# A change to a kernel

A Trainium2 kernel in raw Bass. Each change is traced through the code before it is run; then its result is given, and at the end why.

## The inputs

From the reference program:

~~~python
kernel_name = 'mk_conv_preact_d4_conv_nchw16_r4_758e38'
~~~

The reference program's inputs, by name, type and shape:

~~~text
x: float32 [8, 16, 128, 128]
L0_conv_weights: float32 [16, 16, 3, 3]
L0_conv_biases: float32 [16]
L2_conv_weight: float32 [16, 16, 3, 3]
L3_conv_K: float32 [3, 3, 16, 16]
~~~

## The kernel

This version passes the check below. Parts that the changes do not touch are left out, as marked.

~~~python
import concourse.bass as bass
import numpy as np
from concourse import mybir
from contextlib import ExitStack
B, C, H, W = 8, 16, 128, 128
G = 8
GC = C // G
EPS = 1e-5
TAPS = 3
WIN = 8
OUT_ROWS = WIN - TAPS + 1
NBLK = -(-H // OUT_ROWS)
# ... lines 13 to 15 left out
SPLIT_G = [(0, 4), (4, 4), (8, 4), (12, 4), (16, 4), (20, 2)]
NG = len(SPLIT_G)
WN = TAPS * OP
NMAT = 4
ROUNDS = C // (2 * NMAT)
NCHK = C // NMAT
POWERS = 4
APPLIED = 4
# ... lines 24 to 27 left out
K_HOT = K_TAP + TAPS * OUT_ROWS
# ... lines 29 to 33 left out
def shape_constants():
    c = np.zeros((128, K_ALL), np.float32)
    q = np.arange(128)
    row, ch = q // C, q % C
# ... lines 38 to 49 left out
            res[r * C + k, 1, r - 1, k] = 1.0
    c[:, K_RES:K_RES + WN] = res.reshape(128, WN)
# ... lines 52 to 58 stand in the diff
    c[:, K_EDGE + 1] = row != WIN - 1
    c[:, K_EDGE + 2] = row == 0
    c[:, K_EDGE + 3] = row == WIN - 1
    return c
def at(per, b, n=0):
    return b * per + n
def wait(eng, sem, value):
    if isinstance(value, int) and value <= 0:
        return
    eng.wait_ge(sem, value)
def build(nc, x, w0, b0, w2, w3, consts, y, rows_dram):
    f32, f32r = mybir.dt.float32, mybir.dt.float32r
    ALU, ACT, AX = mybir.AluOpType, mybir.ActivationFunctionType, mybir.AxisListType
    ctx = ExitStack()
    with ctx:
        def sb(name, shape, dt=f32):
            return ctx.enter_context(nc.sbuf_tensor(name, shape, dt))
        def pb(name, shape):
            return ctx.enter_context(nc.psum_tensor(name, shape, f32))
        def sem(name):
            return ctx.enter_context(nc.semaphore(name))
# ... lines 80 to 85 left out
        onehot = cst[:, K_HOT:K_HOT + G]
        edge_keep = cst[:, K_EDGE:K_EDGE + 2]
        edge_drop = cst[:, K_EDGE + 2:K_EDGE + 4]
        ones_mean = sb("ones_mean", [128, 128])
        ones_var = sb("ones_var", [128, 128])
# ... lines 91 to 133 left out
        cA, cC = Conv("A", w0), Conv("C", w2)
        cD = Conv("D", w3, cA.d)
        cA1 = Lodger("A1", cA, cC)
        s_pad = sem("pad_C_ready")
        bias = sb("bias", [OP, 1])
        x1 = sb("x1", [H, C, W])
        x2 = sb("x2", [H, C, W])
# ... lines 141 to 146 stand in the diff
        tC = sb("tC", [128, 6, G])
        pick = sb("pick", [128, 2, G])
        RX, RY, RY2, RZ, RZ2, RC, VT = ([sb(f"{n}{s}", [128, NMAT, 128]) for s in range(2)]
# ... lines 150 to 156 left out
        scl = sb("scl", [128, 4, C])
        conv_ps = [pb(f"conv_ps{i}", [128, 4, W]) for i in range(2)]
        R_ps = [pb(f"R_ps{s}", [128, NMAT, 128]) for s in range(2)]
        V_ps = [pb(f"V_ps{s}", [128, NMAT, 128]) for s in range(2)]
        win_ps = pb("win_ps", [128, 512])
# ... lines 162 to 167 stand in the diff
        sC_bn, sC_sum, sC_ve, sC_sd = (sem(f"rows_C_{n}") for n in ("stat", "sum", "var", "sqrt"))
        s_chainB = sem("chain_B")
# ... lines 170 to 181 left out
        s_Rp = sem("R_product")
        s_Vp = sem("V_product")
        s_R = sem("R_ready")
        s_V = sem("V_ready")
        s_U = sem("U_ready")
        s_half = sem("y_plus_y2_ready")
        s_E = sem("z_plus_z2_ready")
        s_C3 = sem("y_y2_z_ready")
# ... lines 190 to 197 left out
        s_tail = [sem(f"last_win_D{p}_loaded") for p in range(3)]
# ... lines 199 to 201 left out
        def windows_of(groups):
            return sum(SPLIT_G[g][1] for g in groups)
# ... lines 204 to 210 stand in the diff
            second = isinstance(b, int) and b == 1
            win = (cA1 if second else cA).win
            by_sp, by_pool = (s_xsp1, s_xpool1) if second else (s_xsp, cA.s_win)
            if second:
                eng.wait_ge(s_zero, 2)
            else:
                wait(eng, cA.s_dl, at(NG, b - 1, g + 1))
            k0, kn = SPLIT_G[g]
# ... lines 219 to 224 left out
        def store_x1(sp, b):
# ... lines 226 to 228 left out
            for g, (k0, kn) in enumerate(SPLIT_G):
                sp.wait_ge(cA.s_out, at(NG, b, g + 1))
                regular = min(kn, NBLK - 1 - k0)
# ... lines 232 to 238 left out
        def load_x1(sp, b):
            wait(sp, s_keep, at(1, b))
            wait(sp, s_U, at(NCHK, b - 1, 2))
            sp.wait_ge(s_x1d, at(16 * n_x1d, b, 16 * n_x1d))
            for c0 in (0, C // 2):
# ... lines 244 to 250 stand in the diff
        def store_x2_edges(sp, b):
            sp.wait_ge(s_x2, at(NCHK, b, NCHK))
            sp.dma_start(rows_dram[0:1, :, :], x2[H - 1:H, :, :]).then_inc(s_xs, 16)
            sp.dma_start(rows_dram[H + 1:H + 2, :, :], x2[0:1, :, :]).then_inc(s_xs, 16)
        def load_x2(sp, b, g):
            if g == 0:
                wait(sp, cC.s_dl, at(NG, b))
                if isinstance(b, int) and b == 0:
                    sp.wait_ge(cA.s_dl, 2 * NG)
                sp.wait_ge(s_xs, at(16 * n_xs, b, 16 * n_xs))
            k0, kn = SPLIT_G[g]
            regular = min(kn, NBLK - 1 - k0)
# ... lines 263 to 269 stand in the diff
            sp.wait_ge(cC.s_out, at(NG, b, NG))
            wait(sp, cD.s_dl, at(NG, b))
            o, w, last = cC.out, cD.win, NBLK - 1
            above = window_row(last) - OUT_ROWS * (last - 1)
            below = OUT_ROWS * last - (LAST_ROW + 1)
            sp.dma_start(w[C:C + OP, :, :], o[:, :, :]).then_inc(cD.s_win, 16)
            sp.dma_start(w[0:C, 1:last, :], o[OP - C:OP, 0:last - 1, :]).then_inc(cD.s_win, 16)
            sp.dma_start(w[0:C, last, :], o[above * C:(above + 1) * C, last - 1, :]).then_inc(cD.s_win, 16)
            sp.dma_start(w[(WIN - 1) * C:, 0:last - 1, :], o[0:C, 1:last, :]).then_inc(cD.s_win, 16)
# ... lines 279 to 282 left out
        def windows_from_windows_last(sp):
            o, w, last = cC.out, cD.win, NBLK - 1
# ... lines 285 to 297 left out
        def store_y(sp, b, groups=range(NG), done=None):
# ... lines 299 to 301 left out
            wait(sp, s_ycol, at(1, b, 1))
            if 0 in groups:
                sp.dma_start(rows(H - 1, H), cC.out[OP - C:OP, NBLK - 1, :]).then_inc(s_yrow, 16)
            for g in groups:
                k0, kn = SPLIT_G[g]
                wait(sp, cD.s_out, at(NG, b, g + 1))
                for k in reversed(range(k0, k0 + kn)):
                    if k < NBLK - 1:
                        sp.dma_start(rows(OUT_ROWS * k, OUT_ROWS * (k + 1)), cD.out[:, k, :]).then_inc(done, 16)
# ... lines 311 to 322 stand in the diff
            def __call__(self, ins):
                self.n += 1
                ins.then_inc(self.s, 1)
                self.eng.wait_ge(self.s, at(self.per, self.b, self.n))
# ... lines 327 to 333 stand in the diff
        def shares(dve, link, c, b, main, last):
            rows, j = (OP, 2) if is_tail(c, b) else (128, 0)
            link(dve.tensor_tensor(col(c, PART, rows=rows), last, share[0:rows, j + 1:j + 2], ALU.mult))
            dve.scalar_tensor_tensor(col(c, SUM, rows=rows), main, share[0:rows, j:j + 1],
                                     col(c, PART, rows=rows), ALU.mult, ALU.add).then_inc(c.s_stat, 1)
        def win_stats_1(dve, c, b, *parts):
            n, last = (n_x3 if c is cD else n_x), NBLK // 3
            tail = is_tail(c, b)
            rows, src = (OP, cC.out) if tail else (128, c.win)
            for part in parts:
                turn = b if c is cD or (isinstance(b, int) and b == 0) else b - 1
                if c is cA1 and part < 2:
                    dve.wait_ge(*((s_xsp1, 16 * n_xs_sp), (s_xpool1, 16 * n))[part])
                elif c is cA and part == 0:
# ... lines 348 to 354 stand in the diff
                if part == 2:
                    link = Chain(dve, c.s_chain, NWIN, b)
                    link(dve.bn_stats(c.bn[0:rows, last, :], src[:, NBLK - 1, :]))
# ... lines 358 to 363 stand in the diff
            link = Chain(dve, c.s_chain, NWIN, b, NWIN_1)
            rows = OP if is_tail(c, b) else 128
            dve.wait_ge(c.s_sum, at(2, b, 1))
# ... lines 367 to 384 left out
            if is_tail(c, b):
                dve.wait_ge(s_first, 1)
                dve.memset(col(c, SPARE), 0.0).then_inc(c.s_fix, 1)
# ... lines 388 to 390 left out
        def last_window(dve, c):
            return dve.tensor_scalar(c.win[:, NBLK - 1, :], c.win[:, NBLK - 1, :], edge_keep[:, 1:2],
                                     col(c, ADD + 1), ALU.mult, ALU.add)
        def win_stats_3(dve, c, b):
            link = Chain(dve, c.s_chain, NWIN, b, NWIN_1 + NWIN_2)
# ... lines 396 to 402 stand in the diff
            if c is not cA1:
                wait(dve, c.s_acc, at(NG, b))
            if c is cC and isinstance(b, int) and b == 0:
# ... lines 406 to 410 left out
        def low_parts(dve, c, b, g):
            k0, kn = SPLIT_G[g]
            dve.wait_ge(c.s_dh, at(NG, b, g + 1))
            dve.scalar_tensor_tensor(c.d[:, 1, k0:k0 + kn, 1:W + 1], c.win[:, k0:k0 + kn, :], col(c, MEAN),
                                     c.d[:, 0, k0:k0 + kn, 1:W + 1].bitcast(f32),
                                     ALU.subtract, ALU.subtract).then_inc(c.s_dl, 1)
        def high_parts(act, c, b, g):
            k0, kn = SPLIT_G[g]
# ... lines 419 to 429 left out
            if g == 0:
                act.wait_ge(c.s_fix, at(1, b, 1))
                if c is not cA1:
                    wait(act, c.s_acc, at(NG, b))
                if c is cC and isinstance(b, int) and b == 0:
# ... lines 435 to 442 stand in the diff
            rows = OP if is_tail(c, b) else 128
            pe.wait_ge(c.s_stat, at(2, b, 1))
            pe.matmul(win_ps[:, 0:1], same_group[0:rows, :], col(c, SUM, rows=rows), start=True, stop=True)\
                .then_inc(c.s_sum, 1)
        def win_var(pe, c, b):
            rows = OP if is_tail(c, b) else 128
# ... lines 449 to 488 stand in the diff
            if g == 0:
                pe.wait_ge(c.s_w, at(1, b, 1))
            pe.wait_ge(c.s_dl, at(NG, b, g + 1))
            if c is cC:
                pe.wait_ge(s_pad, at(NG, b, g + 1))
            if beside and g < 2:
                pe.wait_ge(s_V0, at(NCHK, b + 1, 2 + g + 1))
            elif g >= 2:
                pe.wait_ge(c.s_out, at(NG, b, g - 1))
            elif prev is not None:
                pe.wait_ge(prev[0].s_out, at(NG, prev[1], NG - 1 + g))
            n = 0
            for dx in range(TAPS):
                for wp, dp in ((0, 0), (0, 1), (1, 0)):
                    ins = pe.matmul(conv_ps[g % 2][0:OP, 0:kn, :], c.w[:, wp, dx * OP:(dx + 1) * OP],
                                    c.d[:, dp, k0:k0 + kn, dx:dx + W], start=n == 0, stop=n == 8)
                    n += 1
            ins.then_inc(c.s_acc, 1)
        def conv_out(act, c, b, g):
            k0, kn = SPLIT_G[g]
# ... lines 509 to 535 left out
        per_R = NCHK * POWERS
# ... lines 537 to 539 left out
        def n_R(r, k, s):
            return 2 * POWERS * r + 2 * k + s + 1
# ... lines 542 to 571 left out
        def pe_norms(pe, b, prev, nxt):
            wait(pe, s_x2, at(NCHK, b))
            for ch in range(NCHK):
                if ch == NCHK - 1:
                    pe_gram(pe, b, 0)
                pe.wait_ge(s_DN, at(NCHK, b, ch + 1))
# ... lines 578 to 583 left out
                    ins = pe.transpose(T_ps[ch][:, m, :], DN[:, NMAT * ch + m, :], ident)
# ... lines 585 to 594 stand in the diff
                    pe.wait_ge(s_abs, at(1, b, 1))
                    pe.transpose(row_ps[0:2 * C, 128:256], sums[:, :, :].rearrange("p a c -> p (a c)"), ident)\
# ... lines 597 to 601 left out
        def products(pe, out, lhsT, rhs, done):
            for m in range(NMAT):
                ins = pe.matmul(out[:, m, :], lhsT[:, m, :], rhs[:, m, :], start=True, stop=True)
            ins.then_inc(done, 1)
        def pe_square(pe, b, r):
# ... lines 607 to 616 stand in the diff
                pe.wait_ge(s_R, at(per_R, b, n_R(r, k - 1, s)))
                products(pe, R_ps[s], (RY, RY, RZ)[k - 1][s], (RY, RY2, RZ)[k - 1][s], s_Rp)
        def pe_apply(pe, b, r, j):
            for s in range(2):
                ch = 2 * r + s
                if j == 1:
                    pe.wait_ge(s_R, at(per_R, b, n_R(r, POWERS - 1, s)))
                else:
                    pe.wait_ge((s_E, s_C3)[j - 2], at(NCHK, b, ch + 1))
                pe.wait_ge(s_V, at(per_V, b, n_V(r, j - 1, s)))
                products(pe, V_ps[s], (RZ2, RX, RC)[j - 1][s], V[ch] if j == 1 else VT[s], s_Vp)
# ... lines 628 to 635 stand in the diff
                    pe_gram(pe, i, j + 1)
# ... lines 637 to 670 stand in the diff
                conv_group(pe, cC, i, g, (cD, i - 1))
            win_mean(pe, cD, i)
# ... lines 673 to 675 left out
        def act_sqrt(act, s_ve, s_sd, out, in_, b):
            act.wait_ge(s_ve, at(1, b, 1))
            act.activation(out, in_, ACT.Sqrt).then_inc(s_sd, 1)
        def act_norms(act, b, prev, nxt):
# ... lines 680 to 695 stand in the diff
        def act_U(act, b, ch):
# ... lines 697 to 701 left out
        def act_DN(act, b, ch):
            if ch == 0:
                act.wait_ge(sB_bn, at(2, b, 2))
                wait(act, s_Gr, at(NCHK, b))
            for g in range(ch * NMAT // GC, (ch + 1) * NMAT // GC):
                ins = act.activation(DN[:, GC * g:GC * (g + 1), :], x1[:, GC * g:GC * (g + 1), :], ACT.Identity,
                                     bias=tB[:, 0, g:g + 1], scale=-1.0)
            ins.then_inc(s_DN, 1)
        def win_sqrt(act, c, b):
            act_sqrt(act, c.s_ve, c.s_sd, col(c, SD), col(c, VE), b)
        def keep_x1(act, b):
            wait(act, s_xs, at(16 * n_xs, b))
            c1 = NMAT * NCHK // 2
            act.activation(x2[:, c1:C, :], x1[:, c1:C, :], ACT.Copy).then_inc(s_keep, 1)
        def act_cycle(act, i, prev, nxt, nxt2):
            act_norms(act, i, prev, nxt)
            for k in range(POWERS):
                act_step(act, i, 0, k, 0)
                if k == 0:
                    act_U(act, i, 0)
# ... lines 722 to 761 stand in the diff
                high_parts(act, cC, i, g)
            for g in range(NG):
                conv_out(act, cC, i, g)
            win_sqrt(act, cD, i)
            for g in range(NG):
# ... lines 767 to 775 stand in the diff
                dve.wait_ge(s_DN, at(NCHK, b, ch + 1))
                dve.tensor_reduce(sums[:, 0, NMAT * ch:NMAT * (ch + 1)], DN[:, NMAT * ch:NMAT * (ch + 1), :],
# ... lines 778 to 808 stand in the diff
            if ch >= 2:
                dve.wait_ge(s_Vp, at(per_Vp, b, n_Vp(0, 2, s)))
            for m in range(NMAT):
                ins = dve.scalar_tensor_tensor(RX[s][:, m, :], R_ps[s][:, m, :],
                                               scl[:, 1, NMAT * ch + m:NMAT * ch + m + 1], ident,
                                               ALU.mult, ALU.subtract)
            ins.then_inc(s_R0, 1)
        def dve_step(dve, b, r, j, s):
            ch = 2 * r + s
            dve.wait_ge(s_Vp, at(per_Vp, b, n_Vp(r, j, s)))
            if j == 0:
                dve.wait_ge(s_V0s, at(NCHK, b, ch + 1))
                if ch == 0:
                    dve.wait_ge(s_sc, at(1, b, 1))
                for m in range(NMAT):
                    ins = dve.scalar_tensor_tensor(V[ch][:, m, :], V_ps[s][:, m, :],
                                                   scl[:, 2, NMAT * ch + m:NMAT * ch + m + 1],
                                                   U[ch][:, m, :], ALU.mult, ALU.add)
                ins.then_inc(s_V, 1)
            elif j < APPLIED - 1:
                dve.wait_ge(s_V, at(per_V, b, n_V(r, 0, s)))
                dve.tensor_tensor(VT[s][:, :, :], V_ps[s][:, :, :], V[ch][:, :, :], ALU.add).then_inc(s_V, 1)
            else:
                dve.wait_ge(s_U, at(NCHK, b, ch + 1))
                if ch == 0:
                    wait(dve, s_xs, at(16 * n_xs, b))
# ... lines 835 to 855 stand in the diff
            n = (cA, cC, cD).index(c) * (2 * TAPS - 1) + (2 * dy if dy else 1)
            dve.tensor_tensor(
                tmp if dy else base,
                c.compact[:, dy, :, :].unsqueeze(2).broadcast_to([128, TAPS, OUT_ROWS, C]),
                tap_mask[:, dy, :].unsqueeze(1).unsqueeze(3).broadcast_to([128, TAPS, OUT_ROWS, C]),
                ALU.mult).then_inc(s_toep, 1)
            dve.wait_ge(s_toep, n)
            if dy:
# ... lines 864 to 958 stand in the diff
            for g in range(NG):
# ... lines 960 to 965 left out
        def pool_pads(pool, b, *groups):
            for g in groups:
                k0, kn = SPLIT_G[g]
# ... lines 969 to 972 left out
        def pool_add(pool, b, ch):
# ... lines 974 to 976 left out
            kept = x1 if ch < 2 else x2
# ... lines 978 to 995 stand in the diff
            pool_powers(pool, i, 0)
# ... lines 997 to 1058 left out
        def _(act):
# ... lines 1060 to 1070 left out
            for g in range(3, NG):
                high_parts(act, cA1, 1, g)
# ... lines 1073 to 1092 stand in the diff
            for g in range(NG):
                low_parts(dve, cA1, 1, g)
        @block.vector
        def _(dve):
            for c in (cA, cA1, cD):
                dve.memset(c.win[:, 0, :], 0.0)
                dve.memset(c.win[:, NBLK - 1, :], 0.0).then_inc(s_zero, 1)
            dve.wait_ge(s_cst, 16)
            dve.wait_ge(s_wld, 16)
# ... lines 1102 to 1113 stand in the diff
        def _(pe):
            pe.wait_ge(s_cst, 16)
# ... lines 1116 to 1118 left out
            for g in range(NG):
                conv_group(pe, cA, 0, g, None)
                if g == 2:
                    win_mean(pe, cA1, 1)
                if g == 3:
# ... lines 1124 to 1132 stand in the diff
    import concourse.bacc as bacc
    from concourse.bass_utils import run_bass_kernel_spmd
# ... lines 1135 to 1152 left out
~~~

## The check

Each version is built for the chip and then run in the instruction-level simulator with its race detector on. The run must end, and the outputs must be finite and agree with the reference within bounds. A version can fail by a data race, a semaphore race, a deadlock, NaN or inf, wrong values, a read of memory that it has not written, or a refusal by the build. The simulator fills memory that was never written with NaN and refuses most reads of bytes that still belong to an earlier tile.

## Change 1, to the kernel above

~~~diff
--- before.py
+++ after.py
@@ -52,7 +52,7 @@
     tap = np.zeros((128, TAPS, OUT_ROWS), np.float32)
     for dy in range(TAPS):
         for r in range(OUT_ROWS):
-            tap[(row == r + dy), dy, r] = 1.0
+            tap[(row == r + dy), dy, r] = 2.0
     c[:, K_TAP:K_TAP + TAPS * OUT_ROWS] = tap.reshape(128, -1)
     c[q, K_HOT + ch // GC] = 1.0
     c[:, K_EDGE + 0] = row != 0
@@ -141,6 +141,7 @@
         DN = sb("DN", [H, C, W])
         st = sb("st", [128, G, 6])
         st_C = sb("st_C", [128, G, 6])
+        dev_C = sb("dev_C", [128, 2, G * 2])
         x1_dram = nc.dram_tensor("x1_dram", (H, C, W), f32, kind="Internal").ap()
         dev = sb("dev", [128, 2, G * 2])
         tB = sb("tB", [128, 6, G])
@@ -162,6 +163,7 @@
         row_ps = pb("row_ps", [128, 512])
         s_xsp = sem("x_loaded_by_sp")
         s_xsp1, s_xpool1 = sem("x_1_loaded_by_sp"), sem("x_1_loaded_by_pool")
+        s_first_C = [sem(f"win_C_group_{g}_loaded") for g in range(2)]
         s_x1d = sem("x1_rows_in_dram")
         s_x1 = sem("x1_rows_loaded")
         sB_bn, sB_sum, sB_ve, sB_sd = (sem(f"rows_B_{n}") for n in ("stat", "sum", "var", "sqrt"))
@@ -204,7 +206,7 @@
         n_xs_sp, n_x = windows_of(SP_X), windows_of(POOL_X)
         n_x1d, n_x1 = NG + 1, 2
         n_xs = NCHK + 2
-        n_x2 = NG + 1
+        n_x2 = NG - 1
         n_x3 = 5
         n_y = NBLK
         def load_x(eng, b, g):
@@ -244,7 +246,7 @@
                 sp.dma_start(x1[:, c0:c0 + C // 2, :], x1_dram[:, c0:c0 + C // 2, :]).then_inc(s_x1, 16)
         def store_x2(sp, b, ch):
             if ch == 0:
-                wait(sp, cC.s_win, at(16 * n_x2, b))
+                wait(sp, cC.s_dl, at(NG, b))
             sp.wait_ge(s_x2, at(NCHK, b, ch + 1))
             cs = slice(NMAT * ch, NMAT * (ch + 1))
             sp.dma_start(rows_dram[1:H + 1, cs, :], x2[:, cs, :]).then_inc(s_xs, 16)
@@ -263,7 +265,8 @@
             def windows(first_row, n):
                 return bass.AP(tensor=rows_dram.tensor, offset=rows_dram.offset + first_row * C * W,
                                ap=[[W, WIN * C], [OUT_ROWS * C * W, n], [1, W]])
-            sp.dma_start(cC.win[:, k0:k0 + regular, :], windows(OUT_ROWS * k0, regular)).then_inc(cC.s_win, 16)
+            sp.dma_start(cC.win[:, k0:k0 + regular, :], windows(OUT_ROWS * k0, regular))\
+                .then_inc(s_first_C[g] if g < 2 else cC.s_win, 16)
             if regular < kn:
                 sp.dma_start(cC.win[:, NBLK - 1:NBLK, :], windows(LAST_ROW + 1, 1)).then_inc(cC.s_win, 16)
         def windows_from_windows(sp, b):
@@ -311,12 +314,10 @@
                     else:
                         first = FULL - (LAST_ROW + 1)
                         sp.dma_start(rows(FULL, H - 1), cD.out[first * C:OP - C, k, :]).then_inc(done, 16)
-        def newton(dve, link, inv, ve, sd, t1, t2):
-            link(dve.reciprocal(t1, sd))
-            link(dve.tensor_tensor(t2, t1, t1, ALU.mult))
-            link(dve.tensor_tensor(t2, t2, ve, ALU.mult))
-            link(dve.tensor_scalar(t2, t2, -0.5, 1.5, ALU.mult, ALU.add))
-            link(dve.tensor_tensor(inv, t1, t2, ALU.mult))
+        def half_rsqrt(dve, link, inv, ve, sd, t):
+            link(dve.reciprocal(t, sd))
+            link(dve.scalar_tensor_tensor(t, ve, t, sd, ALU.mult, ALU.add))
+            link(dve.reciprocal(inv, t))
         class Chain:
             def __init__(self, eng, s, per, b, done=0):
                 self.eng, self.s, self.per, self.b, self.n = eng, s, per, b, done
@@ -327,7 +328,7 @@
         MEAN, NEG, VE, SD, T1, T2, INV, OUTB, DEV, ADD, SPARE, PART, SUM = 0, 1, 2, 3, 4, 5, 6, 7, 8, 10, 12, 13, 14
         def col(c, j, n=1, rows=128):
             return c.col[0:rows, j:j + n]
-        NWIN_1, NWIN_2, NWIN_3 = 3, 8, 5
+        NWIN_1, NWIN_2, NWIN_3 = 3, 8, 3
         NWIN = NWIN_1 + NWIN_2 + NWIN_3 + 2
         def is_tail(c, b):
             return c is cD and isinstance(b, int) and b == B - 1
@@ -348,7 +349,7 @@
                     dve.wait_ge(s_xsp, at(16 * n_xs_sp, turn, 16 * n_xs_sp))
                 elif not tail and c is not cA1 and part == (1 if c is cA else 0):
                     dve.wait_ge(c.s_win, at(16 * n, turn, 16 * n))
-                for j in (range(3), range(3, 6), range(6, last))[part]:
+                for j in (range(3), range(3, 6), range(6, last), ())[part]:
                     if tail:
                         dve.wait_ge(cC.s_out, at(NG, b, (3 * j + 2) // SPLIT_G[0][1] + 1))
                     dve.bn_stats(c.bn[0:rows, j, :], src[:, 3 * j:3 * j + 3, :])
@@ -358,6 +359,8 @@
                     dve.memset(col(c, SPARE), 0.0)
                     dve.bn_aggr(c.mv[0:rows, 0, :], c.bn[0:rows, 0:last, :])
                     link(dve.bn_aggr(c.mv[0:rows, 1, :], c.bn[0:rows, last, :]))
+                if part == 3:
+                    link = Chain(dve, c.s_chain, NWIN, b, NWIN_1 - 1)
                     shares(dve, link, c, b, c.mv[0:rows, 0, 0:1], c.mv[0:rows, 1, 0:1])
                     assert link.n == NWIN_1
         def win_stats_2(dve, c, b):
@@ -396,7 +399,7 @@
             dve.wait_ge(c.s_sum, at(2, b, 2))
             dve.tensor_scalar(col(c, VE), win_ps[:, 1:2], EPS, None, ALU.add).then_inc(c.s_ve, 1)
             dve.wait_ge(c.s_sd, at(1, b, 1))
-            newton(dve, link, col(c, INV), col(c, VE), col(c, SD), col(c, T1), col(c, T2))
+            half_rsqrt(dve, link, col(c, INV), col(c, VE), col(c, SD), col(c, T1))
         def win_weights(dve, c, b):
             conv_weights(dve, Chain(dve, c.s_chain, NWIN, b, NWIN - 2), c, b, col(c, INV))
         def conv_weights(dve, link, c, b, inv):
@@ -435,8 +438,10 @@
                     act.wait_ge(cA.s_acc, 2 * NG)
                 if c is cA:
                     wait(act, cD.s_acc, at(NG, b - 2))
-                if c is cC:
-                    act.wait_ge(c.s_win, at(16 * n_x2, b, 16 * n_x2))
+            if c is cC and g < 2:
+                act.wait_ge(s_first_C[g], at(16, b, 16))
+            if c is cC and g == 2:
+                act.wait_ge(c.s_win, at(16 * n_x2, b, 16 * n_x2))
             act.activation(c.d[:, 0, k0:k0 + kn, 1:W + 1], c.win[:, k0:k0 + kn, :], ACT.Identity,
                            bias=col(c, NEG)).then_inc(c.s_dh, 1)
         def win_mean(pe, c, b):
@@ -449,40 +454,38 @@
             pe.wait_ge(c.s_stat, at(2, b, 2))
             pe.matmul(win_ps[:, 1:2], same_group[0:rows, :], col(c, SUM, rows=rows), start=True, stop=True)\
                 .then_inc(c.s_sum, 1)
-        NROW = 4 + 5
         def row_stats_1(dve, rows, st, s_bn, g0, g1):
             for g in range(g0, g1):
                 ins = dve.bn_stats(st[:, g, :], rows[:, GC * g:GC * (g + 1), :])
             if g1 == G:
                 ins.then_inc(s_bn, 1)
-        def row_stats_2(dve, link, st, s_bn, s_sum, t, b):
+        def row_stats_2(dve, link, st, dev, s_bn, s_sum, t, b):
             mean = t[:, 0, :]
             halves = st[:, :, :].rearrange("p g (a t) -> p (g a) t", t=3)
             dve.wait_ge(s_bn, at(2, b, 1))
             dve.wait_ge(s_sum, at(2, b, 1))
-            link(dve.tensor_reduce(mean, row_ps[:, 0:2 * G].rearrange("p (g a) -> p g a", a=2), AX.X, ALU.add))
+            link(dve.tensor_reduce(mean, row_sums(st)[:, 0:2 * G].rearrange("p (g a) -> p g a", a=2), AX.X, ALU.add))
             d, sq = dev[:, 0, :], dev[:, 1, :]
             link(dve.tensor_tensor(d.rearrange("p (g a) -> p g a", a=2),
                                    halves[:, :, 1].rearrange("p (g a) -> p g a", a=2),
                                    mean.unsqueeze(2).broadcast_to([128, G, 2]), ALU.subtract))
             link(dve.scalar_tensor_tensor(sq, d, float(GC * W // 2), d, ALU.mult, ALU.mult))
             dve.tensor_tensor(sq, sq, halves[:, :, 2], ALU.add).then_inc(s_bn, 1)
-        def row_stats_3(dve, link, s_sum, s_ve, t, b):
-            dve.wait_ge(s_sum, at(2, b, 2))
-            link(dve.tensor_reduce(t[:, 4, :], row_ps[:, 2 * G:4 * G].rearrange("p (g a) -> p g a", a=2),
+        def row_sums(st):
+            return row_ps[:, 0:4 * G] if st is not st_C else win_ps[:, 320:320 + 4 * G]
+        def row_stats_3(dve, link, b):
+            dve.wait_ge(sB_sum, at(2, b, 2))
+            link(dve.tensor_reduce(tB[:, 4, :], row_sums(st)[:, 2 * G:4 * G].rearrange("p (g a) -> p g a", a=2),
                                    AX.X, ALU.add))
-            dve.tensor_scalar(t[:, 2, :], t[:, 4, :], EPS, None, ALU.add).then_inc(s_ve, 1)
-        def row_stats_4(dve, link, s_sd, t, b):
-            dve.wait_ge(s_sd, at(1, b, 1))
-            newton(dve, link, t[:, 1, :], t[:, 2, :], t[:, 3, :], t[:, 4, :], t[:, 5, :])
+            dve.tensor_scalar(tB[:, 2, :], tB[:, 4, :], EPS, None, ALU.add).then_inc(sB_ve, 1)
         def row_mean(pe, st, s_bn, s_sum, b):
             pe.wait_ge(s_bn, at(2, b, 1))
-            pe.matmul(row_ps[:, 0:2 * G], ones_mean[:, :],
+            pe.matmul(row_sums(st)[:, 0:2 * G], ones_mean[:, :],
                       st[:, :, :].rearrange("p g (a t) -> p (g a) t", t=3)[:, :, 1],
                       start=True, stop=True).then_inc(s_sum, 1)
-        def row_var(pe, s_bn, s_sum, b):
+        def row_var(pe, st, dev, s_bn, s_sum, b):
             pe.wait_ge(s_bn, at(2, b, 2))
-            pe.matmul(row_ps[:, 2 * G:4 * G], ones_var[:, :], dev[:, 1, :], start=True, stop=True)\
+            pe.matmul(row_sums(st)[:, 2 * G:4 * G], ones_var[:, :], dev[:, 1, :], start=True, stop=True)\
                 .then_inc(s_sum, 1)
         def conv_group(pe, c, b, g, prev, beside=False):
             k0, kn = SPLIT_G[g]
@@ -585,10 +588,6 @@
                 ins.then_inc(s_T, 1)
             pe_gram(pe, b, 1)
             for g in range(NG):
-                if nxt and prev and g == 1:
-                    win_mean(pe, cA, b + 1)
-                if nxt and prev and g == 5:
-                    win_var(pe, cA, b + 1)
                 if prev:
                     conv_group(pe, cC, b - 1, g, None, True)
                 if g == 2:
@@ -607,10 +606,10 @@
             for s in range(2):
                 ch = 2 * r + s
                 pe.wait_ge(s_R0, at(NCHK, b, ch + 1))
+                products(pe, R_ps[s], RX[s], RX[s], s_Rp)
                 pe.wait_ge(s_V0, at(NCHK, b, ch + 1))
                 if r > 0:
                     pe.wait_ge(s_x2, at(NCHK, b, ch - 1))
-                products(pe, R_ps[s], RX[s], RX[s], s_Rp)
                 products(pe, V_ps[s], RX[s], V[ch], s_Vp)
         def pe_power(pe, b, r, k):
             for s in range(2):
@@ -628,8 +627,13 @@
         def pe_cycle(pe, i, prev, nxt, nxt2):
             pe_norms(pe, i, prev, nxt)
             pe_square(pe, i, 0)
-            for k in range(1, POWERS):
-                pe_power(pe, i, 0, k)
+            if prev and nxt:
+                win_mean(pe, cA, i + 1)
+            pe_power(pe, i, 0, 1)
+            pe_power(pe, i, 0, 2)
+            if prev and nxt:
+                win_var(pe, cA, i + 1)
+            pe_power(pe, i, 0, 3)
             for j in range(1, APPLIED):
                 pe_apply(pe, i, 0, j)
                 if j < 3:
@@ -637,34 +641,37 @@
             for g in range(NG):
                 if prev and nxt:
                     conv_group(pe, cA, i + 1, g, (cC, i - 1))
-                if prev and nxt and g == 2:
+                if prev and nxt and g == 3:
                     win_mean(pe, cD, i - 1)
                 if prev and nxt and g == 4:
                     win_var(pe, cD, i - 1)
             beside = (cA, i + 1) if nxt else (cC, i - 1)
             pe_square(pe, i, 1)
-            for k in range(1, POWERS):
-                pe_power(pe, i, 1, k)
-                if not nxt and k == 1:
-                    win_mean(pe, cD, i - 1)
-                if not nxt and k == 3:
-                    win_var(pe, cD, i - 1)
-            filler = 1 if nxt else 2
-            for j in range(1, APPLIED):
-                pe_apply(pe, i, 1, j)
-                if prev and j == filler:
-                    conv_group(pe, cD, i - 1, 0, beside)
-            if nxt:
-                row_mean(pe, st, sB_bn, sB_sum, i + 1)
-            for g in range(1, NG):
+            if not nxt:
+                win_mean(pe, cD, i - 1)
+            pe_power(pe, i, 1, 1)
+            pe_power(pe, i, 1, 2)
+            if not nxt:
+                win_var(pe, cD, i - 1)
+            pe_power(pe, i, 1, 3)
+            pe_apply(pe, i, 1, 1)
+            if prev and nxt:
+                conv_group(pe, cD, i - 1, 0, beside)
+            pe_apply(pe, i, 1, 2)
+            pe_apply(pe, i, 1, 3)
+            for g in range(1 if nxt else 0, NG):
                 if prev:
                     conv_group(pe, cD, i - 1, g, beside)
-                if nxt and g == 1:
-                    row_var(pe, sB_bn, sB_sum, i + 1)
-                if g == 2:
+                if nxt and g == 2:
+                    row_mean(pe, st, sB_bn, sB_sum, i + 1)
+                if nxt and g == 2 and not prev:
+                    row_var(pe, st, dev, sB_bn, sB_sum, i + 1)
+                if g == (3 if nxt else 2):
                     row_mean(pe, st_C, sC_bn, sC_sum, i)
-                if g == 3:
-                    row_var(pe, sC_bn, sC_sum, i)
+                if nxt and g == 4 and prev:
+                    row_var(pe, st, dev, sB_bn, sB_sum, i + 1)
+                if g == (4 if nxt else 3):
+                    row_var(pe, st_C, dev_C, sC_bn, sC_sum, i)
         def pe_end(pe):
             i = B - 1
             for g in range(NG):
@@ -680,16 +687,15 @@
             for ch in range(NCHK):
                 act.wait_ge(s_T, at(NCHK, b, ch + 1))
                 act.activation(V[ch][:, :, :], T_ps[ch][:, :, :], ACT.Copy).then_inc(s_V0, 1)
+            if isinstance(b, int) and b == 1:
+                high_parts(act, cC, 0, 0)
+                high_parts(act, cC, 0, 1)
             for g in range(NG):
                 if prev and g < 2:
                     high_parts(act, cC, b - 1, 2 + 2 * g)
                     high_parts(act, cC, b - 1, 3 + 2 * g)
                 if prev:
                     conv_out(act, cC, b - 1, g)
-                if nxt and prev and g == 5:
-                    win_sqrt(act, cA, b + 1)
-                if nxt and prev and g >= 3:
-                    high_parts(act, cA, b + 1, g - 3)
         def act_step(act, b, r, k, s):
             act.wait_ge(s_Rp, at(per_R, b, n_R(r, k, s)))
             act.activation((RY, RY2, RZ, RZ2)[k][s][:, :, :], R_ps[s][:, :, :], ACT.Copy).then_inc(s_R, 1)
@@ -722,40 +728,46 @@
                 act_step(act, i, 0, k, 1)
                 if k == 0:
                     act_U(act, i, 1)
-            if nxt and prev:
-                for g in range(3, NG):
+                if prev and nxt and k == 2:
+                    win_sqrt(act, cA, i + 1)
+            if prev and nxt:
+                for g in range(NG):
                     high_parts(act, cA, i + 1, g)
             keep_x1(act, i)
             act_U(act, i, 2)
             act_U(act, i, 3)
-            for g in range(NG):
-                if nxt and prev:
+            if prev and nxt:
+                for g in range(NG):
                     conv_out(act, cA, i + 1, g)
-                if nxt and prev and g >= 3:
-                    high_parts(act, cD, i - 1, g - 3)
-                if nxt and prev and g == 4:
-                    win_sqrt(act, cD, i - 1)
+                    if g == 4:
+                        high_parts(act, cD, i - 1, 0)
+                    if g == 5:
+                        high_parts(act, cD, i - 1, 1)
+                        win_sqrt(act, cD, i - 1)
             for k in range(POWERS):
                 act_step(act, i, 1, k, 0)
                 act_step(act, i, 1, k, 1)
-                if k == 3 and not nxt:
+                if k == 2 and not nxt:
                     win_sqrt(act, cD, i - 1)
-            for g in range(NG):
-                if prev and not (nxt and g < 3):
+            if prev:
+                for g in range(2 if nxt else 0, NG):
                     high_parts(act, cD, i - 1, g)
             for g in range(NG):
                 if prev:
                     conv_out(act, cD, i - 1, g)
-                if nxt and g == 1:
+                if nxt and g == 2:
                     act_DN(act, i + 1, 0)
                     act_DN(act, i + 1, 1)
-                if nxt and g == 2:
+                if nxt and g == 3:
                     act_DN(act, i + 1, 2)
                     act_DN(act, i + 1, 3)
+                if nxt and g == 4:
                     act_sqrt(act, sB_ve, sB_sd, tB[:, 3, :], tB[:, 2, :], i + 1)
-            act_sqrt(act, sC_ve, sC_sd, tC[:, 3, :], tC[:, 2, :], i)
-            high_parts(act, cC, i, 0)
-            high_parts(act, cC, i, 1)
+                if g == (4 if nxt else 3):
+                    act_sqrt(act, sC_ve, sC_sd, col(cC, SD), col(cC, VE), i)
+            if prev:
+                high_parts(act, cC, i, 0)
+                high_parts(act, cC, i, 1)
         def act_end(act):
             i = B - 1
             for g in range(2, NG):
@@ -767,9 +779,9 @@
                 high_parts(act, cD, i, g)
             for g in range(NG):
                 conv_out(act, cD, i, g)
-        NROW_B = NROW + 1
-        perB = NROW_B + 5
-        perRC = NROW + 7
+        NROW_B = 4
+        perB = NROW_B + 8
+        perRC = 14
         def dve_norms(dve, b, prev, nxt):
             link = Chain(dve, s_chainB, perB, b, NROW_B)
             for ch in range(NCHK):
@@ -778,31 +790,37 @@
                                   AX.X, ALU.add, apply_absolute_value=True)
             if prev:
                 low_parts(dve, cC, b - 1, 2)
-                low_parts(dve, cC, b - 1, 3)
             for ch in range(NCHK):
                 dve.wait_ge(s_V0, at(NCHK, b, ch + 1))
                 ins = dve.tensor_reduce(sums[:, 1, NMAT * ch:NMAT * (ch + 1)], V[ch][:, :, :],
                                         AX.X, ALU.add, apply_absolute_value=True)
             ins.then_inc(s_abs, 1)
             if prev:
-                low_parts(dve, cC, b - 1, 4)
-                low_parts(dve, cC, b - 1, 5)
+                low_parts(dve, cC, b - 1, 3)
             dve.wait_ge(s_nT, at(1, b, 1))
             link(dve.tensor_reduce(top[:, :], row_ps[0:2 * C, 128:256], AX.X, ALU.max))
             dve.tensor_scalar(diag[:, :], ident[0:2 * C, 0:2 * C], top[:, :], None, ALU.mult)\
                 .then_inc(s_dg, 1)
-            if nxt and prev:
-                win_stats_2(dve, cA, b + 1)
+            if prev:
+                low_parts(dve, cC, b - 1, 4)
+                low_parts(dve, cC, b - 1, 5)
+                dve_rows_B_end(dve, link, b)
             dve.wait_ge(s_nB, at(1, b, 1))
             link(dve.tensor_copy(norms[:, :], row_ps[:, 256:256 + C]))
             link(dve.tensor_tensor(scl[:, 0, :], norms[:, :], row_ps[:, 256 + C:256 + 2 * C], ALU.mult))
             link(dve.reciprocal(scl[:, 1, :], scl[:, 0, :]))
             dve_R0(dve, b, 0)
-            link(dve.tensor_tensor(scl[:, 2, :].rearrange("p (g a) -> p g a", a=GC),
-                                   scl[:, 1, :].rearrange("p (g a) -> p g a", a=GC),
-                                   tB[:, 4, :].unsqueeze(2).broadcast_to([128, G, GC]), ALU.mult))
+            if not prev:
+                dve_R0(dve, b, 1)
+                dve_rows_B_end(dve, link, b)
+            link(dve.scalar_tensor_tensor(scl[:, 2, :].rearrange("p (g a) -> p g a", a=GC),
+                                          scl[:, 1, :].rearrange("p (g a) -> p g a", a=GC), 0.5,
+                                          tB[:, 4, :].unsqueeze(2).broadcast_to([128, G, GC]),
+                                          ALU.mult, ALU.mult))
             dve.tensor_scalar(scl[:, 3, :], scl[:, 2, :], -1.0, None, ALU.mult).then_inc(s_sc, 1)
-            dve_R0(dve, b, 1)
+            if prev:
+                dve_R0(dve, b, 1)
+            assert link.n == perB, link.n
         def dve_R0(dve, b, ch):
             s = ch % 2
             dve.wait_ge(s_Gr, at(NCHK, b, ch + 1))
@@ -835,21 +853,28 @@
                 dve.tensor_tensor(x2[:, NMAT * ch:NMAT * (ch + 1), :], V_ps[s][:, :, :],
                                   U[ch][:, :, :], ALU.add).then_inc(s_x2, 1)
         def dve_rows_C_mean(dve, link, b):
-            row_stats_2(dve, link, st_C, sC_bn, sC_sum, tC, b)
+            row_stats_2(dve, link, st_C, dev_C, sC_bn, sC_sum, tC, b)
             link(dve.tensor_tensor(pick[:, 0, :], tC[:, 0, :], onehot, ALU.mult))
             link(dve.tensor_reduce(col(cC, MEAN), pick[:, 0, :], AX.X, ALU.add))
             dve.tensor_scalar(col(cC, NEG), col(cC, MEAN), -1.0, None, ALU.mult).then_inc(cC.s_fix, 1)
             link(dve.tensor_copy(col(cC, OUTB), col(cC, MEAN)))
+        def dve_rows_C_var(dve, link, b):
+            dve.wait_ge(sC_sum, at(2, b, 2))
+            link(dve.tensor_reduce(tC[:, 4, :], row_sums(st_C)[:, 2 * G:4 * G].rearrange("p (g a) -> p g a", a=2),
+                                   AX.X, ALU.add))
+            link(dve.tensor_tensor(pick[:, 1, :], tC[:, 4, :], onehot, ALU.mult))
+            link(dve.tensor_reduce(col(cC, T2), pick[:, 1, :], AX.X, ALU.add))
+            dve.tensor_scalar(col(cC, VE), col(cC, T2), EPS, None, ALU.add).then_inc(sC_ve, 1)
         def dve_rows_C_weights(dve, link, b):
-            row_stats_4(dve, link, sC_sd, tC, b)
-            link(dve.tensor_tensor(pick[:, 1, :], tC[:, 1, :], onehot, ALU.mult))
-            link(dve.tensor_reduce(col(cC, INV), pick[:, 1, :], AX.X, ALU.add))
+            dve.wait_ge(sC_sd, at(1, b, 1))
+            half_rsqrt(dve, link, col(cC, INV), col(cC, VE), col(cC, SD), col(cC, T1))
             conv_weights(dve, link, cC, b, col(cC, INV))
             assert link.n == perRC, link.n
         def dve_rows_B_end(dve, link, b):
-            row_stats_4(dve, link, sB_sd, tB, b)
-            link(dve.tensor_tensor(tB[:, 4, :], tB[:, 2, :], tB[:, 1, :], ALU.mult))
-            assert link.n == NROW_B, link.n
+            dve.wait_ge(sB_sd, at(1, b, 1))
+            link(dve.reciprocal(tB[:, 5, :], tB[:, 3, :]))
+            link(dve.tensor_tensor(tB[:, 1, :], tB[:, 2, :], tB[:, 5, :], ALU.mult))
+            link(dve.tensor_tensor(tB[:, 4, :], tB[:, 1, :], tB[:, 3, :], ALU.add))
         def stationary(dve, c, dy):
             base = c.base[:, :].rearrange("p (x r c) -> p x r c", x=TAPS, r=OUT_ROWS)
             tmp = c.scaled[:, :].rearrange("p (x r c) -> p x r c", x=TAPS, r=OUT_ROWS)
@@ -864,95 +889,103 @@
                 dve.tensor_tensor(base, base, tmp, ALU.add).then_inc(s_toep, 1)
                 dve.wait_ge(s_toep, n + 1)
         def dve_cycle(dve, i, prev, nxt, nxt2):
+            middle = prev and nxt
             dve_norms(dve, i, prev, nxt)
-            if nxt and prev:
+            if middle:
+                win_stats_1(dve, cA, i + 1, 2, 3)
+            dve_step(dve, i, 0, 0, 0)
+            if middle:
+                win_stats_2(dve, cA, i + 1)
+            dve_step(dve, i, 0, 0, 1)
+            if middle:
                 win_stats_3(dve, cA, i + 1)
-                win_weights(dve, cA, i + 1)
-                low_parts(dve, cA, i + 1, 0)
-                low_parts(dve, cA, i + 1, 1)
-            dve_step(dve, i, 0, 0, 0)
-            dve_step(dve, i, 0, 0, 1)
-            if nxt and prev:
-                low_parts(dve, cA, i + 1, 2)
-            if not prev:
-                for c in (cC, cD):
-                    for dy in range(TAPS):
-                        stationary(dve, c, dy)
+            if not nxt:
+                win_stats_1(dve, cD, i - 1, 0)
             dve_step(dve, i, 0, 1, 0)
             dve_step(dve, i, 0, 1, 1)
-            if nxt and prev:
-                low_parts(dve, cA, i + 1, 3)
+            if middle:
+                win_weights(dve, cA, i + 1)
+            if not nxt:
+                win_stats_1(dve, cD, i - 1, 1)
             dve_step(dve, i, 0, 2, 0)
             dve_step(dve, i, 0, 2, 1)
-            if nxt and prev:
-                low_parts(dve, cA, i + 1, 4)
-            dve_step(dve, i, 0, 3, 0)
-            dve_step(dve, i, 0, 3, 1)
-            if nxt and prev:
-                low_parts(dve, cA, i + 1, 5)
-                win_stats_1(dve, cD, i - 1, 0, 1, 2)
-            dve_R0(dve, i, 2)
-            dve_R0(dve, i, 3)
-            if prev and nxt:
+            if middle:
+                low_parts(dve, cA, i + 1, 0)
+                dve_step(dve, i, 0, 3, 0)
+                dve_step(dve, i, 0, 3, 1)
+                for g in range(1, NG):
+                    low_parts(dve, cA, i + 1, g)
+                win_stats_1(dve, cD, i - 1, 0, 1, 2, 3)
+                dve_R0(dve, i, 2)
                 win_stats_2(dve, cD, i - 1)
-            if nxt2:
-                win_stats_1(dve, cA, i + 2, 0)
-            if prev and nxt:
+                dve_R0(dve, i, 3)
+                if nxt2:
+                    win_stats_1(dve, cA, i + 2, 0)
                 win_stats_3(dve, cD, i - 1)
                 win_weights(dve, cD, i - 1)
+                low_parts(dve, cD, i - 1, 0)
+            else:
+                dve_R0(dve, i, 2)
+                dve_step(dve, i, 0, 3, 0)
+                dve_R0(dve, i, 3)
+                dve_step(dve, i, 0, 3, 1)
+                if nxt2:
+                    win_stats_1(dve, cA, i + 2, 0)
             if not nxt:
-                win_stats_1(dve, cD, i - 1, 0, 1, 2)
+                win_stats_1(dve, cD, i - 1, 2, 3)
             dve_step(dve, i, 1, 0, 0)
+            if not nxt:
+                win_stats_2(dve, cD, i - 1)
             dve_step(dve, i, 1, 0, 1)
             if not nxt:
-                win_stats_2(dve, cD, i - 1)
                 win_stats_3(dve, cD, i - 1)
                 win_weights(dve, cD, i - 1)
-            if prev:
-                low_parts(dve, cD, i - 1, 0)
             if nxt2:
-                win_stats_1(dve, cA, i + 2, 1, 2)
-            row_stats_1(dve, x2, st_C, sC_bn, 0, G // 2)
+                win_stats_1(dve, cA, i + 2, 1)
+            if nxt:
+                row_stats_1(dve, x2, st_C, sC_bn, 0, G // 2)
             dve_step(dve, i, 1, 1, 0)
             dve_step(dve, i, 1, 1, 1)
-            if prev:
-                low_parts(dve, cD, i - 1, 1)
             if nxt:
                 dve.wait_ge(s_x1, at(16 * n_x1, i + 1, 16 * n_x1))
                 row_stats_1(dve, x1, st, sB_bn, 0, G // 2)
+            else:
+                low_parts(dve, cD, i - 1, 0)
             dve_step(dve, i, 1, 2, 0)
             dve_step(dve, i, 1, 2, 1)
-            if nxt:
-                row_stats_1(dve, x1, st, sB_bn, G // 2, G)
+            if prev:
+                low_parts(dve, cD, i - 1, 1)
             dve_step(dve, i, 1, 3, 0)
             dve_step(dve, i, 1, 3, 1)
+            if prev:
+                low_parts(dve, cD, i - 1, 2)
             if nxt:
                 link_B = Chain(dve, s_chainB, perB, i + 1)
-                row_stats_2(dve, link_B, st, sB_bn, sB_sum, tB, i + 1)
-            if prev:
-                low_parts(dve, cD, i - 1, 2)
-            if nxt:
-                row_stats_3(dve, link_B, sB_sum, sB_ve, tB, i + 1)
+                row_stats_1(dve, x1, st, sB_bn, G // 2, G)
+            if nxt and not prev:
+                row_stats_2(dve, link_B, st, dev, sB_bn, sB_sum, tB, i + 1)
+            if prev:
+                low_parts(dve, cD, i - 1, 3)
             dve.wait_ge(s_x2, at(NCHK, i, NCHK))
-            row_stats_1(dve, x2, st_C, sC_bn, G // 2, G)
-            if prev:
-                low_parts(dve, cD, i - 1, 3)
+            row_stats_1(dve, x2, st_C, sC_bn, G // 2 if nxt else 0, G)
+            if middle:
+                row_stats_2(dve, link_B, st, dev, sB_bn, sB_sum, tB, i + 1)
+            if prev:
+                low_parts(dve, cD, i - 1, 4)
             link = Chain(dve, s_chainC, perRC, i)
             dve_rows_C_mean(dve, link, i)
             if prev:
-                low_parts(dve, cD, i - 1, 4)
-            row_stats_3(dve, link, sC_sum, sC_ve, tC, i)
-            if prev:
                 low_parts(dve, cD, i - 1, 5)
+            if nxt:
+                row_stats_3(dve, link_B, i + 1)
+            dve_rows_C_var(dve, link, i)
             dve_rows_C_weights(dve, link, i)
             low_parts(dve, cC, i, 0)
             low_parts(dve, cC, i, 1)
-            if nxt:
-                dve_rows_B_end(dve, link_B, i + 1)
         def dve_end(dve):
             for g in range(2, NG):
                 low_parts(dve, cC, B - 1, g)
-            win_stats_1(dve, cD, B - 1, 0, 1, 2)
+            win_stats_1(dve, cD, B - 1, 0, 1, 2, 3)
             win_stats_2(dve, cD, B - 1)
             win_stats_3(dve, cD, B - 1)
             win_weights(dve, cD, B - 1)
@@ -978,18 +1011,24 @@
             pool.tensor_tensor(U[ch][:, :, :], V[ch][:, :, :], kept[:, NMAT * ch:NMAT * (ch + 1), :],
                                ALU.add).then_inc(s_U, 1)
         def pool_powers(pool, b, r):
-            for s in range(2):
+            def y_y2(s):
                 pool.wait_ge(s_R, at(per_R, b, n_R(r, 1, s)))
                 pool.tensor_tensor(RC[s][:, :, :], RY[s][:, :, :], RY2[s][:, :, :], ALU.add).then_inc(s_half, 1)
+            def y_y2_z(s):
+                pool.wait_ge(s_R, at(per_R, b, n_R(r, 2, s)))
+                pool.wait_ge(s_half, at(NCHK, b, 2 * r + s + 1))
+                pool.tensor_tensor(RC[s][:, :, :], RC[s][:, :, :], RZ[s][:, :, :], ALU.add).then_inc(s_C3, 1)
+            def z_z2(s):
+                pool.wait_ge(s_R, at(per_R, b, n_R(r, 3, s)))
+                pool.tensor_tensor(RX[s][:, :, :], RZ[s][:, :, :], RZ2[s][:, :, :], ALU.add).then_inc(s_E, 1)
+            y_y2(0)
+            y_y2(1)
+            y_y2_z(0)
+            z_z2(0)
+            z_z2(1)
+            y_y2_z(1)
             pool_add(pool, b, 2 * r)
             pool_add(pool, b, 2 * r + 1)
-            for s in range(2):
-                pool.wait_ge(s_R, at(per_R, b, n_R(r, 3, s)))
-                pool.tensor_tensor(RX[s][:, :, :], RZ[s][:, :, :], RZ2[s][:, :, :], ALU.add).then_inc(s_E, 1)
-            for s in range(2):
-                ch = 2 * r + s
-                pool.wait_ge(s_half, at(NCHK, b, ch + 1))
-                pool.tensor_tensor(RC[s][:, :, :], RC[s][:, :, :], RZ[s][:, :, :], ALU.add).then_inc(s_C3, 1)
         def pool_cycle(pool, i, prev, nxt, nxt2):
             if prev:
                 pool_pads(pool, i - 1, 2, 3, 4, 5)
@@ -1073,20 +1112,22 @@
             for g in range(NG):
                 conv_out(act, cA1, 1, g)
                 if g == 4:
-                    for ch in range(NCHK):
-                        act_DN(act, 0, ch)
-                    act_sqrt(act, sB_ve, sB_sd, tB[:, 3, :], tB[:, 2, :], 0)
+                    act_DN(act, 0, 0)
+                    act_DN(act, 0, 1)
+            act_DN(act, 0, 2)
+            act_DN(act, 0, 3)
+            act_sqrt(act, sB_ve, sB_sd, tB[:, 3, :], tB[:, 2, :], 0)
             cycles(act, act_cycle)
             act_end(act)
         def first_convs(dve):
-            win_stats_1(dve, cA, 0, 0, 1, 2)
+            win_stats_1(dve, cA, 0, 0, 1, 2, 3)
             dve.wait_ge(s_wrest, 16 * 3)
             win_stats_2(dve, cA, 0)
             win_stats_3(dve, cA, 0)
             win_weights(dve, cA, 0)
             for g in range(NG):
                 low_parts(dve, cA, 0, g)
-            win_stats_1(dve, cA1, 1, 0, 1, 2)
+            win_stats_1(dve, cA1, 1, 0, 1, 2, 3)
             win_stats_2(dve, cA1, 1)
             win_stats_3(dve, cA1, 1)
             win_weights(dve, cA1, 1)
@@ -1102,12 +1143,14 @@
             for dy in range(TAPS):
                 stationary(dve, cA, dy)
             first_convs(dve)
+            for c in (cC, cD):
+                for dy in range(TAPS):
+                    stationary(dve, c, dy)
             dve.wait_ge(s_x1, 16 * n_x1)
             row_stats_1(dve, x1, st, sB_bn, 0, G)
             link = Chain(dve, s_chainB, perB, 0)
-            row_stats_2(dve, link, st, sB_bn, sB_sum, tB, 0)
-            row_stats_3(dve, link, sB_sum, sB_ve, tB, 0)
-            dve_rows_B_end(dve, link, 0)
+            row_stats_2(dve, link, st, dev, sB_bn, sB_sum, tB, 0)
+            row_stats_3(dve, link, 0)
             cycles(dve, dve_cycle)
             dve_end(dve)
         @block.tensor
@@ -1124,9 +1167,9 @@
                     win_var(pe, cA1, 1)
             for g in range(NG):
                 conv_group(pe, cA1, 1, g, (cA, 0))
-                if g == 3:
+                if g == 4:
                     row_mean(pe, st, sB_bn, sB_sum, 0)
-            row_var(pe, sB_bn, sB_sum, 0)
+            row_var(pe, st, dev, sB_bn, sB_sum, 0)
             cycles(pe, pe_cycle)
             pe_end(pe)
 def kernel(x, L0_conv_weights, L0_conv_biases, L2_conv_weight, L3_conv_K):
~~~

### Trace

1. The hunks in order.
 - `tap` becomes 2.0 (constant columns at `K_TAP`).
 - New SBUF `dev_C`; new semaphores `s_first_C[0..1]`; `n_x2` NG+1 → NG-1.
 - `store_x2` waits `cC.s_dl` instead of `cC.s_win`; `load_x2` groups 0 and 1 signal `s_first_C`.
 - `newton` (5 links) becomes `half_rsqrt` (3 links); `NWIN_3` 3; `win_stats_1` gets a part 3.
 - `high_parts` waits per group for cC.
 - Row statistics take `dev` and `row_sums(st)`; C's sums move to `win_ps[:, 320:352]`.
 - `pe_norms`, `pe_square`, `pe_cycle`, `act_norms`, `act_cycle`, `dve_norms` and `dve_cycle` are reordered; perB is 12, perRC is 14.
 - `pool_powers` is reordered; the prologue moves `stationary` for cC and cD, DN, and the row mean.

2. Values. `t = 1/sd`, then `t = ve*t + sd`, about 2·sd, then `inv = 1/t`, half the reciprocal root. `stationary` multiplies `compact` by `tap_mask`; on that path the 2.0 cancels the half. B does not use taps: `tB[:,1] = ve/sd`, `tB[:,4] = ve/sd + sd`, again 2·sd, and `scl[:,2]` gets a factor 0.5. The result sd·scl1 matches the old `ve * inv`. Closed by the `0.5` operand.

3. Chain counts. Windows: part 2 links `bn_stats` and `bn_aggr` (2); part 3 starts at `NWIN_1 - 1` = 2 and `shares` adds one, giving 3. NWIN = 3+8+3+2 = 16.
 B: `row_stats_2` 3, `row_stats_3` 1, so `NROW_B` = 4. In norms: top 1, B_end 3, norms 1, scl0 1, reciprocal 1, scl2 1 = 8; total 12. With `prev` false the same eight come in another order.
 C: 3+3 in mean, 3 in var, 3 in `half_rsqrt`, 2 in `conv_weights` (the old 16 = 9+5+2 confirms 2): 14. All agree with the constants.

4. Window loads. NBLK = 22. Groups 2 to 5 give four DMAs on `cC.s_win`, and group 5 has regular = 1 < 2, so one more: 5 = NG-1, and the wait is for 80 per batch. `s_first_C[g]` gets one DMA of 16 per batch, and `load_x2` waits `cC.s_dl` before the next batch. Can an intermediate count be met by another DMA? The Trainium skill's DMA page warns of two DMAs in flight on one semaphore; here one DMA per semaphore, or the full total of five, is awaited.
 Does the next store overwrite `rows_dram` while it is read? `store_x2` waits `cC.s_dl` ≥ NG·b. Each low part follows its high part, group 2 precedes 3, 4 and 5 on ACT, and those highs waited for every load. Ordered.

5. PSUM. Is the new `row_sums` bank safe? `win_ps` and `row_ps` are separate tensors, each 2 KiB per partition. PE writes C's mean at g == 3 and its variance at g == 4; the variance waits `sC_bn` 2, incremented after the DVE read of the mean. The next `win_mean(cA)` waits `s_stat` from `win_stats_1(..., 3)`, which DVE issues after reading the variance sums. Each matmul is start and stop, so cleared bits in the bank lose no partial sum. B's `row_var` on `row_ps` waits `sB_bn` 2, after DVE's mean read. Uses of `win_ps` in left-out lines cannot be judged.

6. `pe_square` now writes `R_ps[s]` before waiting `s_V0`. Does it overwrite transposes? `conv_group` waits `s_V0` for chunks 3 and 4 before using `conv_ps`, and `products` for V waits `s_V0` for `V[ch]`; `pe_gram(b, 0)` also precedes the last transpose, so `R_ps[0]` is used for grams then. `s_R0` orders DVE's gram read before the square. `V_ps[s]` still waits `s_x2`.

7. Middle cycle, first half (i = 2, cA batch 3). DVE: part 3, step (0,0,0), `win_stats_2`. PE: square, `win_mean`, powers 1 and 2, `win_var`, power 3. ACT reaches `win_sqrt` after k == 2, whose input needs power 2, issued before `win_var`. `win_stats_2` needs only `win_mean`, so no cycle. Parts 0 and 1 of batch i+2 run in the preceding cycle, 2 and 3 in the next; for batch 2 those are cycles 0 and 1. ACT's highs for cA come after all four powers, and DVE's first low after step (0,2,1), before PE needs it.

8. Middle, cD. `cD` shares `cA.d`. ACT writes high D group 0 after `conv_out` of cA group 4, hence after PE finished cA groups 0 to 4; high D 1 follows `conv_out` 5. Those slots are no longer read. `win_mean(cD)` sits after PE group 3, and groups 4 and 5 need outputs 3 and 4 (`g - 1` counts), which ACT produces before its high D 0. `win_var` follows group 4; `win_sqrt` follows high D 1. Low D 0 precedes step (1,0,0), so PE's conv D 0 between applies can start.

9. Middle, tail. DVE: B mean needs PE g == 2; low D 2 and 3 are already done. C mean needs g == 3. Low 4 precedes it, so PE g == 4 runs, then both variances. DVE low 5, `row_stats_3`, C var. ACT waits for both roots after `conv_out` 4; PE's group 5 needs low 6 of the count and output 4, all done. No cycle.

10. Last cycle (i = 7). D parts 0, 1, then 2 and 3 come before step (1,0,0). PE `win_mean` follows square 1, `win_var` follows power 2, and ACT's root follows k == 2. C mean at g == 2 and var at g == 3, root at g == 3. Low D 0 to 5 interleave with no wait on a later instruction.

11. Pool. `y_y2_z` waits `s_half` and R k = 2; `z_z2` waits R k = 3, after PE's V product that reads RX. RC and RZ are refilled only after PE's apply 3, which waits `s_C3`. `s_half`, `s_E` and `s_C3` increment once per chunk in chunk order, and `pool_add` still runs twice. In the non-middle branch `dve_R0(2)` before step (0,3,0) waits apply 2's `s_Vp`, which read RX. Closed.

12. Cycle 0. ACT skips `high_parts(cC, 0, 0/1)` at its end, while DVE still does `low_parts(cC, 0, 0)` there. The highs come in `act_norms` under `isinstance(b, int) and b == 1`, after copies of transposes that need DN, which ACT issued already, and batch 0's `s_x2`, which DVE raises before its low parts of cC. No cycle follows if cycle 1 carries a plain integer. `cycles` is left out; were its index there a register, the highs would be missing. That stays open.

13. Prologue. `stationary` for cC and cD follows `first_convs`, hence the `s_wrest` wait, and its `s_toep` order is unchanged. The row mean after A1 group 4 waits on DVE, which has finished all A1 lows. ACT's DN 0 and 1 wait on that mean; PE group 5 needs only output 4, issued before. Whether the lodger shares `scaled` with cC is left out. `dev_C` adds 64 bytes per partition.

14. Weighing. Counts, values and orders close on the printed lines. The riskiest new access is C's sums in `win_ps`, closed by the `s_stat` wait of the next `win_mean` and the `sC_bn` wait of `row_var`. The residual risk is a deadlock through the `b == 1` test. The forecast is a pass.

Verdict before the run: it passes the check (chance of passing: 68 in 100).

### Result

The version passed the check. It also gave the right result on a Trainium2 chip.

## Why change 1 passed

A near version failed with a data race:

~~~text
PsumBankConflict: PSUM bank conflict (core 0): DVE READ(row_ps) and the earlier PE WRITE(row_ps) both use PSUM bank 7, partitions 0-31, and nothing orders them: the earlier instruction is PE instruction #280 and engine DVE is only synchronized with PE instructions through #279.
Prior Instruction I-4411 :  PE Matmult wait:S[rows_C_stat]>=2 out=[dt.float32@row_ps_set+336:[[512, 128], [1, 16]]] in=[dt.float32@dev_C_set+16:[[32, 128], [1, 16]], dt.float32@ones_var_set:[[128, 128], [1, 128]]] start_tensor_calc=True stop_tensor_calc=True tile_size=(128, 128) tile_position=(0, 0)  update:S[rows_C_sum]++1
[cut]
~~~

From that version to this one:

~~~diff
--- before.py
+++ after.py
@@ -473,5 +473,5 @@
             dve.tensor_tensor(sq, sq, halves[:, :, 2], ALU.add).then_inc(s_bn, 1)
         def row_sums(st):
-            return row_ps[:, 0:4 * G] if st is not st_C else row_ps[:, 320:320 + 4 * G]
+            return row_ps[:, 0:4 * G] if st is not st_C else win_ps[:, 320:320 + 4 * G]
         def row_stats_3(dve, link, b):
             dve.wait_ge(sB_sum, at(2, b, 2))
~~~

The easiest place to break is cycle 0's tail. PE issues `row_var(pe, st, dev, ...)` for B, then `row_mean` and `row_var` for C. DVE reads B's variance sums only later, in `row_stats_3`, after `dve_rows_C_mean`. `row_var` for C waits only for `sC_bn`, which DVE raises before `row_stats_3`, so nothing orders that DVE read against the PE write.

`win_ps[:, 320:320 + 4 * G]` keeps this right: B's read is in `row_ps`, C's write in another PSUM tensor, hence another bank.

The near version put C's sums in `row_ps[:, 320:320 + 4 * G]`: different columns, same bank 7. Its message shows the write at `row_ps_set+336` (320 + 16, the variance columns) with `rows_C_stat>=2`, batch 0's value. DVE is synchronized through #279, likely C's `row_mean`, seen through the mean read's `sC_sum` wait; #280 is the `row_var`. The printed part of the message does not show which DVE read met it. By the printed order it is `row_stats_3`: DVE's read of C's mean comes before the `sC_bn` count that #280 waits for, and its read of C's variance waits for #280's own `sC_sum` count.

The rule is in the message and in the Trainium skill's PSUM page: engines collide by bank and quadrant, disjoint columns included. The near version was not run on a chip.

The trace in hindsight. The forecast was right. Step 5 decided it, with `win_ps` and `row_ps` as separate tensors of 2 KiB per partition. It never paired B's late `row_stats_3` read with C's `row_var` write. Step 14 credits the `s_stat` and `sC_bn` waits, which the near version also has while it fails; the separate bank is what closes that pair.

Step 13 is false: "`dev_C` adds 64 bytes per partition". Its shape `[128, 2, G * 2]` gives 2 × 16 = 32 fp32 values, 128 bytes.

Steps 5, 6, 12 and 13 leaned on left-out lines: other `win_ps` uses, `T_ps`, `cycles` and what the lodger shares. The pass settles the doubt about `b == 1` in step 12.

To carry over. When a change reorders two engines' work on small PSUM results, pair each late read with every write the other engine may already issue into that bank, whatever the columns, and look for a wait or a separate bank.
